# A change to a kernel

A Trainium2 kernel in raw Bass. Each change is traced through the code before it is run; then its result is given, and at the end why.

## The inputs

From the reference program:

~~~python
kernel_name = 'mk_prb_d2_jaxref_r8_d1cbe7'
~~~

The reference program's inputs, by name, type and shape:

~~~text
L0_attn_tokens: float32 [8, 512, 128]
L0_attn_wq: float32 [8, 128, 64]
L0_attn_wk: float32 [8, 128, 64]
L0_attn_wv: float32 [8, 128, 64]
L0_attn_wo: float32 [8, 64, 128]
L0_attn_w_lr: float32 [128, 2]
L0_attn_w_target: float32 [128, 128]
L0_attn_w_gates: float32 [128, 8]
L0_attn_rms_w: float32 [128]
L0_ffn_gate_w: float32 [16, 128]
L0_ffn_gate_bias: float32 [16]
L0_ffn_w1: float32 [16, 64, 128]
L0_ffn_w2: float32 [16, 128, 64]
L0_ffn_w3: float32 [16, 64, 128]
L0_ffn_ws1: float32 [64, 128]
L0_ffn_ws2: float32 [128, 64]
L0_ffn_ws3: float32 [64, 128]
L1_attn_Wq: float32 [128, 128]
L1_attn_Wk: float32 [128, 128]
L1_attn_Wv: float32 [128, 128]
L1_attn_Wo: float32 [128, 128]
L1_ffn_Wqkv: float32 [6, 128, 3072]
L1_ffn_q_scale: float32 [6, 64]
L1_ffn_k_scale: float32 [6, 64]
L1_ffn_Wo: float32 [6, 1024, 128]
L1_ffn_ln_g: float32 [6, 128]
L1_ffn_ln_b: float32 [6, 128]
L1_ffn_W1: float32 [6, 128, 682]
L1_ffn_b1: float32 [6, 682]
L1_ffn_W2: float32 [6, 341, 128]
L1_ffn_b2: float32 [6, 128]
~~~

## The kernel

This version passes the check below. Parts that the changes do not touch are left out, as marked.

~~~python
from contextlib import ExitStack
import numpy as np
import concourse.bass as bass
from concourse import mybir
F32 = mybir.dt.float32
BF16 = mybir.dt.bfloat16
ALU = mybir.AluOpType
ACT = mybir.ActivationFunctionType
AX = mybir.AxisListType
P = 128
D = 128
B, N = 8, 512
T = N // P
NEG = -1.0e30
BANKS, BANK = 8, 512
H0, E0 = 8, 64
PAIRS0 = H0 * E0 // P
EXPERTS, INTER, GROUPS, TOPK, TOPG = 16, 64, 4, 4, 2
CH0 = EXPERTS * INTER // P
# ... lines 20 to 30 left out
class Steps:
    def __init__(self, sem, keys, past=()):
        self.sem, self.keys, self.past = sem, list(keys), set(past)
        self.at = {k: n + 1 for n, k in enumerate(self.keys)}
# ... lines 35 to 37 left out
    def prime(self, eng, but=0):
# ... lines 39 to 41 left out
    def value(self, it, key):
        return (it + 1) * self.n + self.at[key]
    def before(self, it, key):
        return it * self.n + self.at[key]
    def wait(self, eng, it, key):
        if key not in self.past:
            eng.wait_ge(self.sem, self.value(it, key))
    def wait_before(self, eng, it, key):
        if key not in self.past:
            eng.wait_ge(self.sem, self.before(it, key))
    def done(self, ins, key):
        assert self.keys[self.sent % self.n] == key, (key, self.keys[self.sent % self.n])
        self.sent += 1
        ins.then_inc(self.sem, 1)
def settle(eng, passed):
    eng.sem_inc(passed, 1)
class Ring:
    def __init__(self, filled, slots, banks=BANKS):
        self.steps = Steps(filled, [key for key, _ in slots])
        self.banks = banks
# ... lines 62 to 65 left out
    def take(self, pe, it, key):
        n = self.index[key]
        if n >= self.banks:
            for steps, k in self.readers[n - self.banks]:
                steps.wait(pe, it, k)
        else:
            last = max(m for m in range(len(self.readers)) if m % self.banks == n % self.banks)
            for steps, k in self.readers[last]:
                steps.wait_before(pe, it, k)
        return self.bank(key)
# ... lines 76 to 79 left out
        last = max(m for m in range(len(self.readers)) if m % self.banks == n % self.banks)
        return [(steps, steps.at[k]) for steps, k in self.readers[last] if k not in steps.past]
    def take_both(self, pe, it, keys, also=()):
        latest = {}
        for steps, at in [*also, *(one for key in keys for one in self.freed(key))]:
            latest[steps] = max(at, latest.get(steps, at))
        for steps, at in latest.items():
            pe.wait_ge(steps.sem, it * steps.n + at)
        return [self.bank(key) for key in keys]
    def full(self, eng, it, key):
        self.steps.wait(eng, it, key)
        return self.bank(key)
class Chain:
    def __init__(self, eng, sem, n, once=False):
        self.eng, self.sem, self.n, self.sent, self.once = eng, sem, n, 0, once
    def link(self, it, ins):
# ... lines 96 to 101 left out
PARITIES = 2
# ... lines 103 to 106 left out
def score(t):
# ... lines 108 to 130 left out
class Shared:
    def __init__(self, nc, ctx):
        def sb(name, shape, dt=F32):
            return ctx.enter_context(nc.sbuf_tensor(name, shape, dt))
        self.ident = sb("ident", [P, P])
        self.identb = sb("identb", [P, P], BF16)
        self.maskc = sb("maskc", [P, P], BF16)
        self.maskw = sb("maskw", [P, 2, WK], BF16)
        self.eps5 = sb("eps5", [P, 1])
        self.epst = sb("epst", [P, 1])
        self.lnt = sb("lnt", [P, 1])
        self.state = sb("state", [P, B + 1, N + 1])
        self.psum = [ctx.enter_context(nc.psum_tensor(f"psum{b}", [P, BANK], F32)) for b in range(BANKS)]
def routing():
# ... lines 145 to 151 stand in the diff
    out = []
    for n in range(UNITS0 + PV_LAG0):
        if n < UNITS0:
            out.append(("as", n))
        if n - TURN_LAG0 in range(UNITS0):
            out.append(("at", n - TURN_LAG0))
        if n >= PV_LAG0:
            m = n - PV_LAG0
            out.append(("ap", m))
            if m % T == T - 1:
                out.append(("oc", m // T))
        out += extra.get(n, [])
    return out
# ... lines 165 to 172 left out
ROUTE = 13
UNITS0 = PAIRS0 * T
TURN_LAG0, PV_LAG0 = 2, 3
# ... lines 176 to 186 stand in the diff
          + narrow_heads(2, scores_of(3)) + [("bo", 1), ("bn", 3)])
# ... lines 188 to 194 stand in the diff
class Buffers0:
    def __init__(self, nc, ctx):
        def sb(name, shape, dt=F32):
            return ctx.enter_context(nc.sbuf_tensor(name, shape, dt))
        GR = H0 + EXPERTS
        self.maskc_f, self.maskw_f = sb("maskc_f", [P, P]), sb("maskw_f", [P, 2, WK])
        self.wq, self.wk, self.wv = (sb(n, [P, H0 * E0]) for n in ("wq", "wk", "wv"))
        self.wo = sb("wo", [P, PAIRS0, D])
        self.wgr = sb("wgr", [P, GR])
# ... lines 204 to 211 stand in the diff
        self.wv1, self.wo1 = sb("wv1", [P, D]), sb("wo1", [P, D])
        self.xin, self.xr, self.xn, self.tn = (sb(n, [P, T, D]) for n in ("xin", "xr", "xn", "tn"))
        self.stats, self.mv = sb("stats", [P, T, 6]), sb("mv", [P, T, 2])
        self.stats1, self.mv1 = sb("stats1", [P, T, 6]), sb("mv1", [P, T, 2])
        self.lnv, self.rstd, self.ms, self.lnm, self.rrms, self.lnv1, self.rstd1 = (
            sb(n, [P, T]) for n in ("lnv", "rstd", "ms", "lnm", "rrms", "lnv1", "rstd1"))
        self.xnT, self.tT = sb("xnT", [P, N]), sb("tT", [P, N])
        self.egr, self.sig = sb("egr", [P, T, GR]), sb("sig", [P, T, GR])
        self.biased, self.gmax = sb("biased", [P, T, EXPERTS]), sb("gmax", [P, T, GROUPS])
# ... lines 221 to 228 stand in the diff
        self.prob, self.probT = sb("prob", [P, PROBS0, 2, N]), sb("probT", [P, PROBTS0, 2, N])
        self.sums, self.rsum = sb("psums", [P, T, H0]), sb("rsum", [P, T, H0])
        self.gain, self.gT = sb("gain", [P, T, PAIRS0, 32]), sb("gT", [P, N])
        self.oT = sb("oT", [P, PAIRS0, N])
        self.act1, self.hT = sb("act1", [P, 2, N]), sb("hT", [P, CH0 + 1, N])
        self.x1, self.x1n, self.x1T = sb("x1", [P, T, D]), sb("x1n", [P, T, D]), sb("x1T", [P, N])
        self.qz1, self.kz1 = sb("qz1", [P, RANKS, N]), sb("kz1", [P, RANKS, N])
        self.v1a = sb("v1a", [P, T, H1, 32])
        self.nm = sb("nm", [P, 2, T, P])
        self.pb = sb("pb", [P, 2, RANKS, N])
        self.oz, self.rec1, self.on = sb("oz", [P, 2, N]), sb("rec1", [P, RANKS, T, RANKS]), sb("on", [P, T, D])
        self.oT1, self.sumout = sb("oT1", [P, N]), sb("sumout", [P, T, D])
        self.const_loaded, self.const_made, self.passed = (ctx.enter_context(nc.semaphore(n)) for n in
                                                             ("const_loaded", "const_made", "passed0"))
def pass0(nc, io, sh, ctx):
    buf = Buffers0(nc, ctx)
    for order, trips, first, name in ((FIRST, 1, 0, "n"), (HEAD, 1, 0, "h"), (LOOP, B - 1, 1, "m"), (LAST, 1, B, "l")):
        with ExitStack() as inner:
            mixed_layer(nc, io, sh, buf, inner, order, trips, first, name)
def mixed_layer(nc, io, sh, buf, ctx, order, trips, first, name):
    ident, identb, maskc, state, psum = sh.ident, sh.identb, sh.maskc, sh.state, sh.psum
    eps5, epst = sh.eps5, sh.epst
    const_loaded, const_made = buf.const_loaded, buf.const_made
    wq, wk, wv, wo, wgr, rmsw, gbias, w1, w3, w2 = (buf.wq, buf.wk, buf.wv, buf.wo, buf.wgr, buf.rmsw, buf.gbias, buf.w1,
                                                    buf.w3, buf.w2)
    sel, sel0, tie16, tie4, hmq, hmk, kone = buf.sel, buf.sel0, buf.tie16, buf.tie4, buf.hmq, buf.hmk, buf.kone
# ... lines 255 to 261 stand in the diff
    oT1, sumout = buf.oT1, buf.sumout
    gt16 = hT[:, 0:2, :].rearrange("p c n -> p (c n)").rearrange("p (t a b) -> p t a b", t=T, a=EXPERTS)
    eq16 = hT[:, 2:4, :].rearrange("p c n -> p (c n)").rearrange("p (t a b) -> p t a b", t=T, a=EXPERTS)
    GR = H0 + EXPERTS
    has = set(order)
    def sem(what):
        return ctx.enter_context(nc.semaphore(what + "_" + name))
    EVERY = set(FIRST) | set(LOOP)
    def steps(what, step_of):
        found = lambda keys: [x for x in map(step_of, keys) if x is not None]
        keys = found(order)
        return Steps(sem(what) if keys else None, keys, set(found(EVERY)) - set(keys))
    def named(**kinds):
        return lambda key: kinds.get(key[0])
    def placed(*kinds):
        return lambda key: key if key[0] in kinds else None
# ... lines 278 to 281 left out
    def counted(what, kind, n):
        keys, past = each(kind, n)
        return Steps(sem(what) if keys else None, keys, past)
    x_loaded = sem("x_loaded") if ("nx", 0) in has else None
    xr_loaded = sem("xr_loaded") if ("y",) in has else None
    stored = sem("stored") if ("y1",) in has else None
    measured = steps("measured", lambda key: {("nx", 0): "var", ("nx", 1): "ms", ("ln",): "var1"}.get(key))
    normed = steps("normed", lambda key: {("nx", 1): "xn", ("nx", 2): "tn", ("ln",): "x1n"}.get(key))
    moved = steps("moved", named(tt="tT", gr="sig", y="x1", y1="sum", gs="gain"))
    routed = steps("routed", lambda key: "comb" if key == ("rt", ROUTE - 1) else None)
    kspread = steps("kspread", named(k1="k1"))
    maxed = counted("maxed", "as", 2)
    turned_v = steps("turned_v", placed("at"))
# ... lines 295 to 305 stand in the diff
    exped_b = counted("exped_b", "bt", RANKS)
    evicted = steps("evicted", placed("oe", "oc"))
    silued = steps("silued", lambda key: key[1] if key[0] == "h1" else None)
    outs = steps("outs", lambda key: ("oe", key[1]) if key[0] == "bp" and key[2] == T - 1
                 else ("oc", key[1] // T) if key[0] == "ap" and key[1] % T == T - 1 else None)
    link, rlink, passed = sem("link"), sem("rlink"), buf.passed
    def slots_of(key):
        kind, at = key[0], key[1:]
        if kind == "as":
            return [((*key, e), [(exped, (at, e))]) for e in range(2)]
        if kind == "at":
            return [((*key, 0), [(turned_v, key)]), ((*key, 1), [(turned_s, key)])]
# ... lines 318 to 321 left out
        if kind == "ab":
            return [((*key, p), [(gained, (at, p))]) for p in range(PAIRS0)]
        freed = {"tt": (moved, "tT"), "y": (moved, "x1"), "y1": (moved, "sum"), "q1": (qspread, "q1"), "k1": (kspread, "k1"),
# ... lines 325 to 338 stand in the diff
    acc = psum[ACC]
    before_out = {("oe", r): ("oe", r - 1) for r in range(1, RANKS)}
# ... lines 341 to 352 left out
    opening = order is FIRST
# ... lines 354 to 360 left out
    with nc.Block() as block:
        @block.sync
        def _(sp):
            if opening:
                sp.dma_start(xin[:, :, :], io["x"][0:1].rearrange(tokens, p=P)).then_inc(x_loaded, 16)
                for dst, what in loads:
                    sp.dma_start(dst[tuple(slice(None) for _ in dst.shape)], io[what]).then_inc(const_loaded, 16)
                sp.dma_start(wgr[:, 0:H0], io["wgates"]).then_inc(const_loaded, 16)
                sp.dma_start(wgr[:, H0:GR], io["wroute"]).then_inc(const_loaded, 16)
                sp.dma_start(gbias[:, :], io["gbias"].partition_broadcast(P)).then_inc(const_loaded, 16)
                sp.dma_start(tie16[:, :, :], io["tie16"].partition_broadcast(P)).then_inc(const_loaded, 16)
# ... lines 372 to 377 left out
            def body(it, s):
                if ("y",) in has:
                    normed.wait_before(sp, it, "xn")
# ... lines 381 to 383 left out
                    moved.wait_before(sp, it, "x1")
# ... lines 385 to 387 left out
                if ("y1",) in has:
                    moved.wait(sp, it, "sum")
                    settle(sp, passed)
                    done = slice(B - 1, B) if trips == 1 else bass.ds(s - 1, 1)
                    sp.dma_start(io["sums"][done].rearrange(tokens, p=P), sumout[:, :, :]).then_inc(stored, 16)
            each_trip(sp, body)
            if ("y1",) in has:
                sp.wait_ge(stored, 16 * trips + 16)
        @block.gpsimd
        def _(pool):
            if not opening:
                return
            for dst, value in ((eps5[:, :], 1e-5), (epst[:, :], float(np.finfo(np.float32).eps)),
                               (sh.lnt[:, :], LN_TINY_HALF), (v1a[:, :, :, :], 0.0), (nm[:, :, :, :], 0.0),
                               (gain[:, :, :, :], 0.0), (state[:, :, :], 0.0)):
                nc.gpsimd.memset(dst, value).then_inc(const_made, 1)
            pool.wait_ge(const_made, 7)
            nc.gpsimd.memset(v1a[:, :, :, E1:E1 + 1], 1.0).then_inc(const_made, 1)
            pool.wait_ge(const_loaded, ALL_LOADED)
            nc.gpsimd.tensor_copy(identb[:, :], ident[:, :]).then_inc(const_made, 1)
            nc.gpsimd.tensor_copy(maskc[:, :], buf.maskc_f[:, :]).then_inc(const_made, 1)
            nc.gpsimd.tensor_copy(sh.maskw[:, :, :], buf.maskw_f[:, :, :]).then_inc(const_made, 1)
        @block.tensor
        def _(pe):
# ... lines 412 to 418 stand in the diff
                return [psum[b] for b in ring.take_both(pe, it, keys, also)]
            def turn4(it, key, src):
                ps, = take(it, key)
# ... lines 422 to 424 left out
            def product(it, key, lhsT, rhs, m=P):
                ps, = take(it, key)
                ring.steps.done(nc.tensor.matmul(ps[0:m, :], lhsT, rhs, start=True, stop=True), key)
            def free_acc(it, out):
                if out in before_out:
                    evicted.wait(pe, it, before_out[out])
                else:
                    evicted.wait_before(pe, it, ("oc", PAIRS0 - 1))
# ... lines 433 to 458 stand in the diff
                elif kind == "as":
                    p, i, nk = unit(at[0])
                    if i == 0:
                        pe.wait_ge(copied.sem, copied.value(it, ("k", p)))
                        settle(pe, passed)
                    banks = take(it, (*key, 0), (*key, 1))
                    for e in range(2):
                        rows = slice(64 * e, 64 * e + 64)
# ... lines 467 to 471 left out
                elif kind == "at":
                    p, i, nk = unit(at[0])
                    for e in range(2):
                        pe.wait_ge(exped.sem, exped.value(it, (at, e)))
# ... lines 476 to 481 left out
                elif kind == "ap":
# ... lines 483 to 486 left out
                    if at[0] == 0:
                        pe.wait_ge(copied.sem, copied.value(it, ("v", T - 1)))
                        settle(pe, passed)
                    pe.wait_ge(turned_v.sem, turned_v.value(it, ("at", at[0])))
                    pe.wait_ge(turned_s.sem, turned_s.value(it, ("at", at[0])))
# ... lines 492 to 497 left out
                                                    probT[:, at[0] % PROBTS0, e, j * P:(j + 1) * P],
                                                    start=(i == 0 and j == 0), stop=(j == i), skip_group_check=True)
# ... lines 500 to 505 stand in the diff
                elif kind == "ab":
                    pe.wait_ge(copied.sem, copied.value(it, ("ag",)))
                    settle(pe, passed)
                    banks = take(it, *((*key, p) for p in range(PAIRS0)))
                    for p in range(PAIRS0):
# ... lines 511 to 531 stand in the diff
                    settle(pe, passed)
                    ps, = take(it, key)
                    for t in range(T):
# ... lines 535 to 542 left out
                elif kind == "x1t":
                    pe.wait_ge(normed.sem, normed.value(it, "x1n"))
                    settle(pe, passed)
                    turn4(it, key, lambda t: x1n[:, t, :])
                elif kind == "q1":
                    pe.wait_ge(copied.sem, copied.value(it, ("x1t",)))
# ... lines 549 to 558 left out
                elif kind == "bs":
                    r, i = at
                    nk = (i + 1) * P
                    if (r, i) == (0, T - 1):
                        pe.wait_ge(qspread.sem, qspread.value(it, "q1"))
                        pe.wait_ge(kspread.sem, kspread.value(it, "k1"))
                        settle(pe, passed)
                    banks = take(it, *((*key, g) for g in range(RANKS)))
                    for g in range(RANKS):
                        rows = slice(32 * g, 32 * g + 32)
# ... lines 569 to 578 left out
                elif kind == "bt":
# ... lines 580 to 583 left out
                    banks = take(it, *((*key, g) for g in range(RANKS)))
                    for g in range(RANKS):
                        rows = slice(32 * g, 32 * g + 32)
# ... lines 587 to 591 left out
                elif kind == "bp":
# ... lines 593 to 596 left out
                    if at == (0, 0):
                        pe.wait_ge(copied.sem, copied.value(it, ("v1",)))
                        settle(pe, passed)
                    pe.wait_ge(exped_b.sem, exped_b.value(it, (at, RANKS - 1)))
# ... lines 601 to 607 left out
                elif kind == "bo":
                    r = at[0]
                    evicted.wait(pe, it, ("oe", r))
                    settle(pe, passed)
                    turn4(it, key, lambda t: oz[:, r % 2, t * P:(t + 1) * P])
                elif kind == "ot":
                    pe.wait_ge(normed_b.sem, normed_b.value(it, ("bo", RANKS - 1)))
                    settle(pe, passed)
                    turn4(it, key, lambda t: on[:, t, :])
                elif kind == "y1":
                    pe.wait_ge(copied.sem, copied.value(it, ("ot",)))
# ... lines 619 to 624 left out
            def body(it, s):
                for key in order:
                    fill(it, key)
# ... lines 628 to 634 stand in the diff
                act.wait_ge(const_made, ALL_MADE)
            chain = Chain(act, rlink, sum(key in (("nx", 0), ("nx", 1), ("ln",)) for key in order))
            nc.scalar.preload_act_table_set(LN_EXP)
            def full(it, key):
                return psum[ring.full(act, it, key)]
# ... lines 640 to 642 left out
            def read(it, key):
# ... lines 644 to 650 left out
                elif kind == "ln":
                    measured.wait(act, it, "var1")
                    rsqrt(it, "rstd1", rstd1[:, :], lnv1[:, :], mv_of(buf.mv1), 1.0, eps5)
                elif kind == "xt":
# ... lines 655 to 662 stand in the diff
                elif kind == "k":
                    copied.done(nc.scalar.copy(kT[:, at[0], :], full(it, key)[:, :]), key)
                elif kind == "v":
# ... lines 666 to 674 left out
                elif kind == "at":
                    p, i, nk = unit(at[0])
                    turned_s.done(nc.scalar.copy(probT[:, at[0] % PROBTS0, 1, 0:nk], full(it, (*key, 1))[:, 0:nk]), key)
                elif kind == "oc":
                    outs.wait(act, it, key)
# ... lines 680 to 687 stand in the diff
                        gated.wait(act, it, c - 2)
                        settle(act, passed)
# ... lines 690 to 719 left out
        def _(dve):
# ... lines 721 to 723 left out
            if opening:
                dve.wait_ge(const_loaded, ALL_LOADED)
# ... lines 726 to 731 stand in the diff
                for t in range(T):
                    last = V.bn_stats(stats[:, t, :], src[:, t, :])
# ... lines 734 to 738 left out
            def normalize(it, dst, src, mv, scale, key, root, norm):
                measured.wait(dve, it, key)
                rooted.wait(dve, it, root)
# ... lines 742 to 757 left out
            def route(it):
                score = sig[:, :, H0:GR]
# ... lines 760 to 771 left out
                chain.link(it, V.tensor_tensor(by_group(kept), by_group(biased), wide(keep), ALU.mult))
                chain.link(it, V.tensor_tensor(by_group(kept), by_group(kept), wide(pen), ALU.add))
# ... lines 774 to 780 stand in the diff
                if key == ("nx", 0):
# ... lines 782 to 790 stand in the diff
                    for t in range(T):
                        last = V.tensor_tensor_reduce(tn[:, t, :], xn[:, t, :], xn[:, t, :], 1.0, 0.0, ALU.mult, ALU.add,
                                                      ms[:, t:t + 1])
                    measured.done(last, "ms")
                elif key == ("nx", 2):
                    measured.wait(dve, it, "ms")
                    rooted.wait(dve, it, "rrms")
# ... lines 798 to 801 left out
                    moved.done(V.tensor_scalar(tT[:, :], full(it, key)[:, :], rmsw[:, 0:1], None, ALU.mult), "tT")
                elif kind == "gr":
                    copied.wait(dve, it, key)
                    chain.link(it, V.tensor_scalar(sig[:, :, :], egr[:, :, :], 1.0, None, ALU.add))
                    moved.done(V.reciprocal(sig[:, :, :], sig[:, :, :]), "sig")
                elif kind == "rt":
                    if at[0] == 0:
                        moved.wait(dve, it, "sig")
# ... lines 810 to 820 left out
                elif kind == "gs":
                    exped.wait(dve, it, ((UNITS0 - 1,), 1))
# ... lines 823 to 827 left out
                elif kind == "ab":
                    for p in range(PAIRS0):
# ... lines 830 to 849 stand in the diff
                    moved.done(V.tensor_tensor(x1[:, :, :], full(it, key)[:, :].rearrange("p (t d) -> p t d", t=T),
                                               xr[:, :, :], ALU.add), "x1")
                elif kind == "ln":
                    moved.wait_before(dve, it, "x1")
# ... lines 854 to 856 left out
                elif kind == "k1":
# ... lines 858 to 861 left out
                    copied.wait(dve, it, ("x1t",))
# ... lines 863 to 894 left out
def pass1(nc, io, sh, ctx):
    buf = Buffers(nc, ctx)
    transformer(nc, io, sh, buf, ctx, BODY)
    transformer(nc, io, sh, buf, ctx, OF_LAST)
class Buffers:
    def __init__(self, nc, ctx):
        def sb(name, shape, dt=F32):
            return ctx.enter_context(nc.sbuf_tensor(name, shape, dt))
# ... lines 903 to 931 left out
        self.o_loaded, self.ffn_loaded, self.rot_loaded, self.made = (
            ctx.enter_context(nc.semaphore(n)) for n in ("o_loaded", "ffn_loaded", "rot_loaded", "made"))
        self.vmoved = [ctx.enter_context(nc.semaphore(f"vmoved{t}")) for t in range(T)]
def transformer(nc, io, sh, buf, ctx, order):
    last_part = order is OF_LAST
    ident, identb, maskw, state, psum = sh.ident, sh.identb, sh.maskw, sh.state, sh.psum
# ... lines 938 to 944 left out
    def sem(name):
        return ctx.enter_context(nc.semaphore(name + ("_tail" if last_part else "")))
    def steps(name, step_of):
        found = lambda keys: [x for x in map(step_of, keys) if x is not None]
        keys = found(order)
        return Steps(sem(name), keys, set(found(BODY)) - set(keys))
# ... lines 951 to 973 left out
    rooted = steps("rootedl", lambda key: "ffn" if key[0] == "xt" else key[1] if key[0] == "n" else None)
    tcopied = steps("tcopied", place("t"))
    exped = steps("expedl", place("s"))
    turned = steps("turnedl", place("pt"))
    ocopied = steps("ocopied", place("o"))
    affine = steps("affine", last_of("xn", "x2T"))
    gelued = steps("gelued", lambda key: key[1] if key[0] == "gate" else None)
    link, rlink, passed = sem("linkl"), sem("rlinkl"), sem("passedl")
    def readers(key):
        kind, at = key[0], key[1:]
        if kind == "qk":
            return [(squared, at)]
        if kind == "v":
# ... lines 987 to 1006 left out
    ring = Ring(sem("filledl"), [(key, readers(key)) for key in order if key[0] not in ("n", "w", "sa", "oa")])
    def wait_made(steps, eng, it, key, before):
        (steps.wait_before if before else steps.wait)(eng, it, key)
# ... lines 1010 to 1015 left out
    with nc.Block() as block:
        @block.sync
        def _(sp):
# ... lines 1019 to 1061 left out
            with sp.Fori(0, DEPTH) as l:
                it = l * B
                one = bass.ds(l, 1)
# ... lines 1065 to 1146 left out
        def _(pe):
            ring.steps.prime(pe)
            pe.wait_ge(made, 10)
            def score_half(t, banks, pairs):
                last = [None, None]
                for c in pairs:
                    for w in range(4):
                        for p in range(PARITIES):
                            rows = slice(64 * p, 64 * p + 64)
# ... lines 1156 to 1161 left out
            def output_half(t, banks, blocks):
                last = [None, None]
                for k in blocks:
                    for w in range(4):
                        for half in range(2):
                            for p in range(PARITIES):
                                c = 2 * k + half
                                rows = slice(64 * p, 64 * p + 64)
# ... lines 1170 to 1174 left out
            def fill(it, l, s, key):
# ... lines 1176 to 1179 left out
                if kind == "sa":
                    turned_k = (tcopied, tcopied.n + tcopied.at[t, 3])
                    banks = [psum[b] for b in ring.take_both(pe, it, [("s", t, p) for p in range(PARITIES)], [turned_k])]
# ... lines 1183 to 1193 left out
                if kind == "oa":
# ... lines 1195 to 1198 left out
                    banks = [psum[b] for b in ring.take_both(pe, it, [("o", t, p) for p in range(PARITIES)])]
# ... lines 1200 to 1340 left out
        def _(dve):
# ... lines 1342 to 1364 left out
            def read(it, l, s, key):
# ... lines 1366 to 1402 left out
                elif kind == "xt":
# ... lines 1404 to 1411 left out
                    rooted.wait(dve, it, "ffn")
# ... lines 1413 to 1438 left out
def pass2(nc, io, sh, ctx):
    ident, state, psum = sh.ident, sh.state, sh.psum
    def sb(name, shape, dt=F32):
        return ctx.enter_context(nc.sbuf_tensor(name, shape, dt))
    def sem(name):
        return ctx.enter_context(nc.semaphore(name))
    xf, sums, out = sb("xf", [P, N]), sb("sums_in", [P, T, D]), sb("outs", [P, T, D])
    straight, turned, added, loaded, stored, passed = (sem(n) for n in ("straight", "turned", "added", "loaded",
                                                                         "stored2", "passed2"))
    tokens = "s (t p) d -> p (s t) d"
    with nc.Block() as block:
        @block.sync
        def _(sp):
            sp.sem_inc(stored, 16)
            with sp.Fori(0, B) as s:
                sp.wait_ge(added, s + 1)
                settle(sp, passed)
                sp.dma_start(sums[:, :, :], io["sums"][bass.ds(s, 1)].rearrange(tokens, p=P)).then_inc(loaded, 16)
                sp.wait_ge(added, s + 2)
                settle(sp, passed)
                sp.dma_start(io["out"][bass.ds(s, 1)].rearrange(tokens, p=P), out[:, :, :]).then_inc(stored, 16)
            sp.wait_ge(stored, 16 * B + 16)
        @block.scalar
        def _(act):
            with act.Fori(0, B) as s:
                act.wait_ge(turned, s + 1)
                one = bass.ds(s, 1)
                nc.scalar.copy(xf[0:D // 2, :], state[0:D // 2, one, 0:N].rearrange("p s n -> p (s n)"))
                nc.scalar.copy(xf[D // 2:D, :], state[D // 2:D, one, 1:N + 1].rearrange("p s n -> p (s n)")
                               ).then_inc(straight, 1)
        @block.tensor
        def _(pe):
            pe.sem_inc(turned, 1)
            with pe.Fori(0, B) as s:
                pe.wait_ge(straight, s + 1)
                pe.wait_ge(added, s + 1)
                for t in range(T):
                    last = nc.tensor.transpose(psum[0][:, t * P:(t + 1) * P], xf[:, t * P:(t + 1) * P], ident[:, :])
                last.then_inc(turned, 1)
        @block.vector
        def _(dve):
            dve.sem_inc(added, 1)
            with dve.Fori(0, B) as s:
                dve.wait_ge(turned, s + 2)
# ... lines 1483 to 1488 left out
def build(nc, io):
    with ExitStack() as ctx:
        sh = Shared(nc, ctx)
# ... lines 1492 to 1497 left out
def rotary():
# ... lines 1499 to 1506 left out
    scale = base[None, :] ** power[:, None].astype(np.float64)
    scale = np.concatenate([scale, scale], -1)
# ... lines 1509 to 1520 left out
def kernel(**inputs):
    from concourse import bacc
    from concourse.bass_utils import run_bass_kernel_spmd
# ... lines 1524 to 1532 stand in the diff
    gains = (row[:, None] % 32 == 2 * (row[:, None] // 32) + row[None, :] // E0).astype(f)
    earlier = lambda n: np.tril(np.ones((n, n), f), -1)
    flat = lambda w: w.transpose(1, 0, 2).reshape(D, H0 * E0)
# ... lines 1536 to 1566 left out
~~~

## The check

Each version is built for the chip and then run in the instruction-level simulator with its race detector on. The run must end, and the outputs must be finite and agree with the reference within bounds. A version can fail by a data race, a semaphore race, a deadlock, NaN or inf, wrong values, a read of memory that it has not written, or a refusal by the build. The simulator fills memory that was never written with NaN and refuses most reads of bytes that still belong to an earlier tile.

## Change 1, to the kernel above

~~~diff
--- before.py
+++ after.py
@@ -145,7 +145,7 @@
     return [("rt", k) for k in range(ROUTE)]
 def expert_chunks(chunks):
     return [step for c in chunks for step in
-            ([("h1", c), ("h3", c), ("cb", c)] if c < CH0 else [("h1", c), ("h3", c)])]
+            ([("h1", c), ("h3", c), ("g", c - 1)] if c else [("h1", c), ("h3", c)])]
 def projections():
     return [(a, p) for p in range(PAIRS0) for a in "qk"] + [("v", t) for t in range(T)]
 def wide_heads(extra):
@@ -176,11 +176,13 @@
 PROBS0, PROBTS0 = 3, 2
 RANKS = 4
 ACC = BANKS - 1
+QUAD = 4
 SPLIT = {n + 1: [("rt", n)] for n in range(ROUTE)}
-MIXED = [("gs",), ("h1", 0), ("h3", 0), ("ag",), ("ct",), ("cb", 0), ("h1", 1), ("h3", 1), ("cb", 1), ("ab",)]
-EXPERT = MIXED + expert_chunks(range(2, CH0 + 1)) + [("nx", 0), ("nx", 1), ("nx", 2), ("y",)]
-FIRST = [("nx", 0), ("nx", 1), ("nx", 2)]
-HEAD = [("xt",), ("tt",), ("gr",)] + projections() + wide_heads(SPLIT) + EXPERT
+EXPERT = ([("gs",), ("h1", 0), ("h3", 0), ("h1", 1), ("ag",), ("h3", 1), ("cq", 0), ("g", 0), ("ab",)] + [("h1", 2), ("h3", 2), ("g", 1)]
+          + [("cq", 1)] + expert_chunks([3]) + [("nx", 0)] + expert_chunks([4]) + [("nx", 1)] + expert_chunks([5])
+          + [("nx", 2)] + expert_chunks([6, 7, 8]) + [("xt",), ("tt",), ("y",)])
+FIRST = [("nx", 0), ("nx", 1), ("nx", 2), ("xt",), ("tt",)]
+HEAD = [("gr",)] + projections() + wide_heads(SPLIT) + EXPERT
 NARROW_IN = [("x1t",), ("q1",), ("k1",), ("v1",)] + flat(scores_of(0)) + [("bn", 0)]
 NARROW = (narrow_heads(0, scores_of(1)) + [("bn", 1)]
           + narrow_heads(1, scores_of(2)) + [("bo", 0), ("bn", 2)]
@@ -188,7 +190,7 @@
 NARROW_OUT = [("bo", 3), ("ot",), ("y1",)]
 LAST = [("ln",)] + NARROW_IN + NARROW + narrow_heads(3, []) + [("bo", 2)] + NARROW_OUT
 PROJECTED = projections()
-LOOP = ([("xt",), ("tt",), ("gr",), ("ln",)] + PROJECTED[:7] + [("x1t",)] + PROJECTED[7:9] + [("q1",), ("k1",)]
+LOOP = ([("ln",)] + PROJECTED[:6] + [("gr",)] + PROJECTED[6:7] + [("x1t",)] + PROJECTED[7:9] + [("q1",), ("k1",)]
         + PROJECTED[9:10] + [("v1",), ("bs", 0, 3)] + PROJECTED[10:11] + [("bs", 0, 2)] + PROJECTED[11:]
         + [("bs", 0, 1), ("bs", 0, 0), ("bn", 0)] + NARROW + narrow_heads(3, []) + [("bo", 2)]
         + wide_heads({**SPLIT, 1: [("bo", 3), ("rt", 0)], 3: [("ot",), ("rt", 2)], 5: [("y1",), ("rt", 4)]}) + EXPERT)
@@ -204,8 +206,7 @@
         self.rmsw, self.gbias = sb("rmsw", [P, 1]), sb("gbias", [P, EXPERTS])
         self.w1, self.w3 = sb("w1", [P, (EXPERTS + 1) * INTER]), sb("w3", [P, (EXPERTS + 1) * INTER])
         self.w2 = sb("w2", [P, CH0 + 1, D])
-        self.sel = sb("sel", [EXPERTS, CH0, P])
-        self.sel0 = sb("sel0", [P, P])
+        self.sel, self.sel0 = sb("sel", [P, CH0 // QUAD, P]), sb("sel0", [P, P])
         self.tie16, self.tie4 = sb("tie16", [P, EXPERTS, EXPERTS]), sb("tie4", [P, GROUPS, GROUPS])
         self.hmq, self.hmk, self.kone = sb("hmq", [P, RANKS]), sb("hmk", [P, RANKS]), sb("kone", [P, RANKS])
         self.wq1, self.wk1 = sb("wq1", [P, D]), sb("wk1", [P, D])
@@ -221,8 +222,7 @@
         self.gt4, self.eq4 = sb("gt4", [P, T, GROUPS, GROUPS]), sb("eq4", [P, T, GROUPS, GROUPS])
         self.rank4, self.keep, self.pen = (sb(n, [P, T, GROUPS]) for n in ("rank4", "keep", "pen"))
         self.kept = sb("kept", [P, T, EXPERTS])
-        self.rank16, self.comb = sb("rank16", [P, T, EXPERTS]), sb("comb", [P, T, EXPERTS])
-        self.combT = sb("combT", [EXPERTS, N])
+        self.rank16 = sb("rank16", [P, T, EXPERTS])
         self.qT, self.kT = sb("qT", [P, PAIRS0, N]), sb("kT", [P, PAIRS0, N])
         self.v = sb("v", [P, T, H0 * E0])
         self.negmax = sb("negmax", [P, UNITS0, 2])
@@ -255,7 +255,7 @@
     wq1, wk1, wv1, wo1, xin, xr, xn, tn = buf.wq1, buf.wk1, buf.wv1, buf.wo1, buf.xin, buf.xr, buf.xn, buf.tn
     lnv, rstd, ms, lnm, rrms, lnv1, rstd1 = buf.lnv, buf.rstd, buf.ms, buf.lnm, buf.rrms, buf.lnv1, buf.rstd1
     xnT, tT, egr, sig, biased, gmax, gt4, eq4 = buf.xnT, buf.tT, buf.egr, buf.sig, buf.biased, buf.gmax, buf.gt4, buf.eq4
-    rank4, keep, pen, kept, rank16, comb, combT = buf.rank4, buf.keep, buf.pen, buf.kept, buf.rank16, buf.comb, buf.combT
+    rank4, keep, pen, kept, rank16 = buf.rank4, buf.keep, buf.pen, buf.kept, buf.rank16
     qT, kT, v, negmax, prob, probT, sums, rsum = buf.qT, buf.kT, buf.v, buf.negmax, buf.prob, buf.probT, buf.sums, buf.rsum
     gain, gT, oT, act1, hT, x1, x1n, x1T = buf.gain, buf.gT, buf.oT, buf.act1, buf.hT, buf.x1, buf.x1n, buf.x1T
     qz1, kz1, v1a, nm, pb, oz, rec1, on = buf.qz1, buf.kz1, buf.v1a, buf.nm, buf.pb, buf.oz, buf.rec1, buf.on
@@ -295,11 +295,12 @@
     maxed_b = counted("maxed_b", "bs", RANKS)
     augmented = steps("augmented", placed("bn"))
     normed_b = steps("normed_b", placed("bo"))
-    multiplied = steps("multiplied", lambda key: key if key[0] == "cb" else None)
-    gated = steps("gated", lambda key: key[1] if key[0] == "cb" or key == ("h3", CH0) else None)
+    multiplied = steps("multiplied", lambda key: key[1] if key[0] == "h3" and key[1] < CH0 else None)
+    gated = steps("gated", lambda key: key[1] if key[0] == "g" or key == ("h3", CH0) else None)
     gained = counted("gained", "ab", PAIRS0)
     rooted = steps("rooted", lambda key: {("nx", 0): "rstd", ("nx", 1): "rrms", ("ln",): "rstd1"}.get(key))
-    copied = steps("copied", placed("xt", "gr", "q", "k", "v", "x1t", "v1", "ot", "ag", "ct"))
+    copied = steps("copied", placed("xt", "gr", "q", "k", "v", "x1t", "v1", "ot", "ag"))
+    spread = counted("spread", "cq", QUAD)
     qspread = steps("qspread", named(q1="q1"))
     exped = counted("exped", "as", 2)
     turned_s = steps("turned_s", placed("at"))
@@ -325,14 +326,14 @@
                  "bn": (augmented, key), "bo": (normed_b, key)}
         if kind in freed:
             return [(key, [freed[kind]])]
-        if kind in ("xt", "gr", "q", "k", "v", "x1t", "v1", "ot", "ag", "ct"):
+        if kind == "cq":
+            return [((*key, b), [(spread, (at, b))]) for b in range(QUAD)]
+        if kind in ("xt", "gr", "q", "k", "v", "x1t", "v1", "ot", "ag"):
             return [(key, [(copied, key)])]
         if kind == "h1":
             return [(key, [(silued, at[0])])]
         if kind == "h3":
-            return [(key, [(multiplied, ("cb", at[0])) if at[0] < CH0 else (gated, CH0)])]
-        if kind == "cb":
-            return [(key, [(gated, at[0])])]
+            return [(key, [(multiplied, at[0]) if at[0] < CH0 else (gated, CH0)])]
         return []
     slots = [slot for key in order for slot in slots_of(key)]
     ring = Ring(sem("filled"), slots, BANKS - 1) if slots else None
@@ -412,7 +413,6 @@
             if opening:
                 pe.wait_ge(const_loaded, ALL_LOADED)
                 pe.wait_ge(const_made, ALL_MADE)
-                return
             ring.steps.prime(pe)
             outs.prime(pe)
             def take(it, *keys, also=()):
@@ -433,26 +433,24 @@
             def fill(it, key):
                 kind, at = key[0], key[1:]
                 if kind == "xt":
-                    normed.wait_before(pe, it, "xn")
+                    pe.wait_ge(normed.sem, normed.value(it, "xn"))
                     settle(pe, passed)
                     turn4(it, key, lambda t: xn[:, t, :])
                 elif kind == "tt":
-                    normed.wait_before(pe, it, "tn")
+                    pe.wait_ge(normed.sem, normed.value(it, "tn"))
                     settle(pe, passed)
                     turn4(it, key, lambda t: tn[:, t, :])
                 elif kind == "gr":
-                    pe.wait_ge(copied.sem, copied.value(it, ("xt",)))
-                    pe.wait_ge(moved.sem, moved.value(it, "tT"))
-                    settle(pe, passed)
-                    ps, = take(it, key)
+                    ps, = take(it, key, also=[(copied, copied.at["xt",])])
                     for t in range(T):
-                        nc.tensor.matmul(ps[:, t * GR:t * GR + H0], tT[:, t * P:(t + 1) * P], wgr[:, 0:H0],
-                                         start=True, stop=True)
-                        last = nc.tensor.matmul(ps[:, t * GR + H0:(t + 1) * GR], xnT[:, t * P:(t + 1) * P], wgr[:, H0:GR],
+                        last = nc.tensor.matmul(ps[:, t * GR:(t + 1) * GR], xnT[:, t * P:(t + 1) * P], wgr[:, :],
                                                 start=True, stop=True)
                     ring.steps.done(last, key)
                 elif kind in ("q", "k"):
                     w = wq if kind == "q" else wk
+                    if key == PROJECTED[0]:
+                        pe.wait_ge(moved.sem, moved.before(it, "tT"))
+                        settle(pe, passed)
                     product(it, key, w[:, at[0] * P:(at[0] + 1) * P], tT[:, :])
                 elif kind == "v":
                     product(it, key, tT[:, at[0] * P:(at[0] + 1) * P], wv[:, :])
@@ -500,6 +498,7 @@
                     if i == T - 1:
                         outs.done(last, ("oc", p))
                 elif kind == "ag":
+                    pe.wait_ge(routed.sem, routed.value(it, "comb"))
                     pe.wait_ge(moved.sem, moved.value(it, "gain"))
                     settle(pe, passed)
                     turn4(it, key, lambda t: gain[:, t, :, :].rearrange("p b h -> p (b h)"))
@@ -511,21 +510,18 @@
                         rows = slice(32 * p, 32 * p + 32)
                         ring.steps.done(nc.tensor.matmul(banks[p][:, :], sel0[rows, :], gT[rows, :], start=True, stop=True),
                                         (*key, p))
-                elif kind == "ct":
-                    pe.wait_ge(routed.sem, routed.value(it, "comb"))
-                    settle(pe, passed)
-                    ps, = take(it, key)
-                    for t in range(T):
-                        last = nc.tensor.transpose(ps[0:EXPERTS, t * P:(t + 1) * P], comb[:, t, :], ident[:, :])
-                    ring.steps.done(last, key)
                 elif kind in ("h1", "h3"):
                     c, m = at[0], chunk(at[0])
                     product(it, key, (w1 if kind == "h1" else w3)[:, c * P:c * P + m], xnT[:, :], m)
-                elif kind == "cb":
+                elif kind == "cq":
                     if at[0] == 0:
-                        pe.wait_ge(copied.sem, copied.value(it, ("ct",)))
+                        pe.wait_ge(copied.sem, copied.value(it, ("ag",)))
                         settle(pe, passed)
-                    product(it, key, sel[:, at[0], :], combT[:, :])
+                    banks = take(it, *((*key, b) for b in range(QUAD)))
+                    for b in range(QUAD):
+                        rows = slice(32 * b, 32 * b + 32)
+                        ring.steps.done(nc.tensor.matmul(banks[b][:, :], sel[rows, at[0], :], gT[rows, :], start=True, stop=True),
+                                        (*key, b))
                 elif kind == "y":
                     pe.wait_ge(gained.sem, gained.value(it, ((), PAIRS0 - 1)))
                     pe.wait_ge(gated.sem, gated.value(it, CH0))
@@ -628,7 +624,7 @@
             each_trip(pe, body)
         @block.scalar
         def _(act):
-            for one in (rooted, copied, qspread, exped, turned_s, exped_b, evicted, silued):
+            for one in (rooted, copied, spread, qspread, exped, turned_s, exped_b, evicted, silued):
                 one.prime(act)
             if opening:
                 act.wait_ge(const_loaded, ALL_LOADED)
@@ -655,8 +651,11 @@
                     copied.done(nc.scalar.copy(xnT[:, :], full(it, key)[:, :]), key)
                 elif kind == "gr":
                     ps = full(it, key)
-                    copied.done(nc.scalar.activation(egr[:, :, :], ps[:, 0:T * GR].rearrange("p (t c) -> p t c", t=T),
-                                                     ACT.Exp, scale=-1.0), key)
+                    raw = ps[:, 0:T * GR].rearrange("p (t c) -> p t c", t=T)
+                    rooted.wait_before(act, it, "rrms")
+                    for t in range(T):
+                        nc.scalar.activation(egr[:, t, 0:H0], raw[:, t, 0:H0], ACT.Exp, scale=rrms[:, t:t + 1])
+                    copied.done(nc.scalar.activation(egr[:, :, H0:GR], raw[:, :, H0:GR], ACT.Exp), key)
                 elif kind == "q":
                     copied.done(nc.scalar.activation(qT[:, at[0], :], full(it, key)[:, :], ACT.Copy,
                                                      scale=float(E0) ** -0.5), key)
@@ -680,8 +679,9 @@
                     evicted.done(nc.scalar.copy(oT[:, at[0], :], acc[:, :]), key)
                 elif kind == "ag":
                     copied.done(nc.scalar.copy(gT[:, :], full(it, key)[:, :]), key)
-                elif kind == "ct":
-                    copied.done(nc.scalar.copy(combT[:, :], full(it, key)[0:EXPERTS, :]), key)
+                elif kind == "cq":
+                    for b in range(QUAD):
+                        spread.done(nc.scalar.copy(hT[:, QUAD * at[0] + b, :], full(it, (*key, b))[:, :]), (at, b))
                 elif kind == "h1":
                     c, m = at[0], chunk(at[0])
                     if c >= 2:
@@ -726,6 +726,9 @@
                 dve.wait_ge(const_made, ALL_MADE)
             chain = Chain(dve, link, LINKS0[name])
             V = nc.vector
+            if opening:
+                V.tensor_scalar(wgr[:, 0:H0], wgr[:, 0:H0], rmsw[:, 0:1], -1.0, ALU.mult, ALU.mult)
+                V.tensor_scalar(wgr[:, H0:GR], wgr[:, H0:GR], -1.0, None, ALU.mult)
             def full(it, key):
                 return psum[ring.full(dve, it, key)]
             def moments(it, src, stats, mv, key):
@@ -774,7 +777,9 @@
                 yield
                 yield from rank(it, kept[:, :, :], gt16, eq16, tie16, rank16, EXPERTS)
                 chain.link(it, V.tensor_scalar(rank16[:, :, :], rank16[:, :, :], float(TOPK), None, ALU.is_lt))
-                routed.done(V.tensor_tensor(comb[:, :, :], rank16[:, :, :], score, ALU.mult), "comb")
+                quads = [P, T, QUAD, EXPERTS]
+                routed.done(V.tensor_tensor(gain[:, :, :, H0:GR], rank16[:, :, :].unsqueeze(2).to_broadcast(quads),
+                                            score.unsqueeze(2).to_broadcast(quads), ALU.mult), "comb")
             pieces = {}
             def work(it, s, key):
                 kind, at = key[0], key[1:]
@@ -782,9 +787,8 @@
                     dve.wait_ge(x_loaded, (it + 1) * 16)
                     moments(it, xin, buf.stats, buf.mv, "var")
                 elif key == ("nx", 1):
-                    if ring is not None:
-                        ring.steps.wait(dve, it, ("tt",))
-                        settle(dve, passed)
+                    ring.steps.wait_before(dve, it, ("tt",))
+                    settle(dve, passed)
                     normalize(it, xn, xin, buf.mv, rstd, "var", "rstd", "xn")
                     normed.wait(dve, it, "xn")
                     settle(dve, passed)
@@ -830,20 +834,22 @@
                         evicted.wait(dve, it, ("oc", p))
                         settle(dve, passed)
                         gained.done(V.tensor_tensor(oT[:, p, :], full(it, (*key, p))[:, :], oT[:, p, :], ALU.mult), (at, p))
-                elif kind == "cb":
-                    c = at[0]
-                    silued.wait(dve, it, c)
-                    settle(dve, passed)
-                    ps = full(it, ("h3", c))
-                    multiplied.done(V.tensor_tensor(act1[:, c % 2, :], ps[:, :], act1[:, c % 2, :], ALU.mult), key)
-                    multiplied.wait(dve, it, key)
-                    settle(dve, passed)
-                    gated.done(V.tensor_tensor(hT[:, c, :], full(it, key)[:, :], act1[:, c % 2, :], ALU.mult), c)
                 elif key == ("h3", CH0):
                     m = chunk(CH0)
                     silued.wait(dve, it, CH0)
                     settle(dve, passed)
                     gated.done(V.tensor_tensor(hT[0:m, CH0, :], full(it, key)[0:m, :], act1[0:m, CH0 % 2, :], ALU.mult), CH0)
+                elif kind == "h3":
+                    c = at[0]
+                    silued.wait(dve, it, c)
+                    settle(dve, passed)
+                    multiplied.done(V.tensor_tensor(act1[:, c % 2, :], full(it, key)[:, :], act1[:, c % 2, :], ALU.mult), c)
+                elif kind == "g":
+                    c = at[0]
+                    spread.wait(dve, it, ((c // QUAD,), c % QUAD))
+                    multiplied.wait(dve, it, c)
+                    settle(dve, passed)
+                    gated.done(V.tensor_tensor(hT[:, c, :], hT[:, c, :], act1[:, c % 2, :], ALU.mult), c)
                 elif kind == "y":
                     dve.wait_ge(xr_loaded, (it + 1) * 16)
                     settle(dve, passed)
@@ -1524,9 +1530,10 @@
     a = {k: np.asarray(v) for k, v in inputs.items()}
     f = np.float32
     causal, window = masks()
-    pick = np.zeros((EXPERTS, CH0, P), f)
+    pick = np.zeros((P, CH0 // QUAD, P), f)
     for e in range(EXPERTS):
-        pick[e, e // 2, (e % 2) * INTER:(e % 2 + 1) * INTER] = 1.0
+        u, b = divmod(e // 2, QUAD)
+        pick[32 * b + H0 + e, u, (e % 2) * INTER:(e % 2 + 1) * INTER] = 1.0
     row = np.arange(P)
     ranked = (row[:, None] // E1 % RANKS == np.arange(RANKS)[None, :]).astype(f)
     ones = (row[:, None] % 32 == E1 * ((np.arange(RANKS)[None, :] + 1) % RANKS)).astype(f)
~~~

### Trace

1. The diff, hunk by hunk.
- `expert_chunks`: each chunk is now `h1 c, h3 c, g c-1`.
- `EXPERT`, `FIRST`, `HEAD`, `LOOP`: `xt` and `tt` move to the trip's end, and `FIRST` gains them. `cq` and `g` replace `ct` and `cb`.
- Buffers: `sel` becomes [P, 2, P]; `comb` and `combT` go.
- Semaphores: `multiplied` is keyed by `h3`, `gated` by `g` or `("h3", CH0)`, and `spread` is new.
- Ring: `cq` takes four slots freed by `spread`.
- PE: `gr` is one merged matmul per t; `xt`, `tt` and `q` change their waits; `cq` reads `gT`.
- ACT: `gr` scales by `rrms`; `cq` copies into `hT`.
- DVE: `wgr` is scaled in place; `comb` goes into `gain[..., 8:24]`; `h3` and `g` multiply in place.
- Host: `pick` is laid out by quadrant.

2. `FIRST` with PE's `return` removed. The ring has the two slots `xt` and `tt`. `ring.steps.prime(pe)` now runs, and DVE's `ring.steps.wait_before(dve, it, ("tt",))` at trip 0 asks for `at` = 2, which equals `n`. The body of `prime` is left out; the name and the use of `before` suggest it supplies `n`. PE then waits `normed.value(it, "xn")`, which DVE supplies in the same block. This start is consistent.

3. Are `gr` and `q` ordered after the writers of `xnT` and `tT`? In the loop both are written at the end of the previous trip. `gr` takes `also=[(copied, copied.at["xt",])]`, giving `it*n + at`, the previous trip's copy. The first projection waits `moved.before(it, "tT")`. On the other side, `xt` and `tt` come after every reader on PE, and the TensorE page of the Trainium skill states that MATMULs start and complete in program order. ACT and DVE write only after `filled`. Both directions are covered.

4. Arithmetic of `gr`. DVE makes `wgr[:, 0:H0]` = -rmsw·w and negates the rest, after `ALL_LOADED`. PE reads `wgr` first in `HEAD`, a later block. Tokens are on partitions in the result, so `scale=rrms[:, t:t + 1]` is a per-token scalar, and exp(rrms·(-xn·rmsw·w)) is the old exp of the negated gate. `rooted.wait_before(act, it, "rrms")` covers the previous value; ACT overwrites `rrms` later, behind the `chain.link` wait in `rsqrt`. The values agree.

5. `gain` and `gT`. `comb` fills columns 8:24 of each of four 32-column blocks, so after `ag`, row 32b+8+e of `gT` holds expert e. `pick` sets row `32*b + H0 + e` with `u, b = divmod(e // 2, 4)`. For e = 11, e//2 = 5, u = 1, b = 1: row 51, columns 64:128, read by `sel[32:64, 1, :]` against `gT[32:64, :]` into `hT[:, 5, :]`, which is chunk 5. `sel0` is nonzero only where row%32 is below 8, so `ab` ignores the new columns. PE waits for both `routed` "comb" and `moved` "gain" before `ag`. The three tensor_tensor operands have three free dimensions (4, 4, 16). The lines of `gs` that write `gain` are left out, though the memset zeroes the whole buffer first.

6. Could `cq` wedge the ring of seven banks? Before `cq 0` come `h1 0, h3 0, h1 1, ag, h3 1`. Slot `cq 0,3` needs the bank of `h3 0`, freed by `multiplied` 0, which DVE does after `gs`. `ab` 0 to 3 need `h1 1`, `ag`, `h3 1` and `cq 0,0`: silued 1, copied, multiplied 1, spread. DVE does `h3 1` before `g 0`, and ACT copies `cq 0` without any wait on DVE. `cq 1` needs `cq 0,3` and `ab` 0 to 2, all earlier. No cycle appears.

7. `act1` has two halves. ACT's `h1 c` waits `gated` c-2: `h1 2` on `g 0`, `h1 3` on `g 1`, `h1 6` on `g 4` (whose `spread` is from `cq 1`, earlier on ACT), `h1 8` on `g 6`. Each `g` stands before that `h1` in the order. `hT` chunks 0 to 3 also serve as `gt16` and `eq16`, but `cq 0` follows `ag`, which waits for `comb`, after all ranking. These reuses are ordered.

8. Does `y` wait for every writer of `hT`? Its wait is `pe.wait_ge(gated.sem, gated.value(it, CH0))`, with `CH0` = 16·64/128 = 8. The `gated` keys follow the order list. The tail from `expert_chunks([6, 7, 8])` is `h1 6, h3 6, g 5, h1 7, h3 7, g 6, h1 8, h3 8, g 7`. So the keys are 0, 1, 2, 3, 4, 5, 6, 8, 7, giving `at[8]` = 8 and `at[7]` = 9, with n = 9. In `HEAD`, trip 0, `y` waits for 9 + 8 = 17. The increment from `g 7` is the eighteenth.
The assert in `done` accepts this, because DVE issues `("h3", CH0)` and then `g 7` in that very order. Previously the chunk-8 step was last, so its count implied all the others.

9. Is `g 7` ordered before `y` some other way? The context after the `gated` wait goes straight to `settle(pe, passed)` and `take(it, key)`. The slots before `y`, backward, are `tt, xt, h3 8, h1 8, h3 7, h1 7, h3 6`; the seventh back is `h3 6`, freed by `multiplied` 6. For `tt` the seventh back is `h1 6` (silued 6), and for `xt` it is `g`-free as well: `h3 5`, multiplied 5. The waits of `xt` and `tt` on `normed` concern `nx 1` and `nx 2`, before chunk 6. `gained` belongs to `ab`, earlier still. DVE's read of `tt` follows `g 7`, but PE waits on nothing from that read before `y`.

10. What is then unordered: DVE's `V.tensor_tensor(hT[:, c, :], hT[:, c, :], act1[:, c % 2, :], ALU.mult)` with c = 7, against PE's `y` matmuls reading `hT` chunk 7 as one of the CH0+1 chunks. The `y` matmul lines are left out, but `y` is what waits for `gated`, and `w2` has CH0+1 chunks. At 17 PE may start `y` while `g 7` is only starting on DVE. ACT's `spread` copy of chunk 7 is ordered earlier, so the stale bytes would be finite routing weights rather than NaN.

11. Weighing. Spaces, shapes, banks and the other waits hold on the printed lines. The missing order between `g 7` and `y` exists in `HEAD` and in each loop trip, whatever the timing. The race detector should report it before any output comparison; wrong values would be the secondary symptom. The forecast is a data race on `hT[:, 7, :]`.

Verdict before the run: it fails with a data race (chance of passing: 4 in 100).

### Result

The version failed with a data race.

~~~text
RaceCondition: Single-core race (core 0)
READ(hT) without proper synchronization with prior op WRITE(hT) which is DVE instruction #142, but this READ is only synchronized with DVE instructions through #141.
Prior Instruction I-1323 : DVE TensorTensor out=[dt.float32@hT_set+3584:[[4608, 128], [1, 512]]] in=[dt.float32@hT_set+3584:[[4608, 128], [1, 512]], dt.float32@act1_set+512:[[1024, 128], [1, 512]]] op=AluOpType.mult  update:S[gated_h]++1
Current Instruction I-747 :  PE Matmult out=[dt.float32@psum5_set:[[512, 128], [1, 128]]] in=[dt.float32@w2_set+896:[[1152, 128], [1, 128]], dt.float32@hT_set+3584:[[4608, 128], [1, 128]]] start_tensor_calc=False stop_tensor_calc=False tile_size=(128, 128) tile_position=(0, 0) 
~~~

## Trying a fix

Steps 8 to 10 of the trace found this fault. DVE instruction #142, I-1323, is `g 7`: `hT_set+3584` is chunk 7, and it updates `gated_h`. PE's I-747 is the `y` matmul on that chunk, synchronized only through #141. The wait must count key `CH0 - 1`, the last increment.

~~~diff
--- before.py
+++ after.py
@@ -525,5 +525,5 @@
                 elif kind == "y":
                     pe.wait_ge(gained.sem, gained.value(it, ((), PAIRS0 - 1)))
-                    pe.wait_ge(gated.sem, gated.value(it, CH0))
+                    pe.wait_ge(gated.sem, gated.value(it, CH0 - 1))
                     settle(pe, passed)
                     ps, = take(it, key)
~~~

At trip 0 `y` now waits for 9 + 9 = 18, so `g 7` and, before it in DVE order, `("h3", CH0)` are both counted. No deadlock follows: `g 7` needs only `spread` and `multiplied` of chunk 7, filled before `y`. The slot of `("h3", CH0)` is still rightly freed at key `CH0`. The first run stopped in `HEAD`, so a race in `LOOP` or wrong values could still be hidden; the printed waits there appear consistent. Chance of passing: 86 in 100.

The patched version stopped with an error in the simulator.

~~~text
RuntimeError: Attempt to update semaphore #111 stored2 but uncleared and last updated by filled_n
~~~

### A second try, on top of the first

The race of the first try is gone, and a fault that it hid shows. Pass 2's `stored2` received number 111, last updated by `filled_n` of `FIRST` and never cleared. `HEAD` did not take that number at once, so freed numbers likely return only after the fresh ones run out. The change spends five more: `filled_n`, `copied_n` and `moved_n`, because `FIRST` gained `xt` and `tt`, and `spread` in `HEAD` and in `LOOP`. The stack frees last-entered first, so `filled_n` is likely the first number reused; then `stored2` and `passed2` are the two over. A repair that saves numbers must save two. `spread` and `copied` are both incremented by ACT alone, in order, and their priming line is printed; one semaphore per layer can count both.

~~~diff
--- before.py
+++ after.py
@@ -300,6 +300,11 @@
     gained = counted("gained", "ab", PAIRS0)
     rooted = steps("rooted", lambda key: {("nx", 0): "rstd", ("nx", 1): "rrms", ("ln",): "rstd1"}.get(key))
-    copied = steps("copied", placed("xt", "gr", "q", "k", "v", "x1t", "v1", "ot", "ag"))
-    spread = counted("spread", "cq", QUAD)
+    def copies(keys):
+        return [one for key in keys for one in
+                ([(key[1:], b) for b in range(QUAD)] if key[0] == "cq" else
+                 [key] if key[0] in ("xt", "gr", "q", "k", "v", "x1t", "v1", "ot", "ag") else [])]
+    copy_keys = copies(order)
+    copied = Steps(sem("copied") if copy_keys else None, copy_keys, set(copies(EVERY)) - set(copy_keys))
+    spread = copied
     qspread = steps("qspread", named(q1="q1"))
     exped = counted("exped", "as", 2)
@@ -625,5 +630,5 @@
         @block.scalar
         def _(act):
-            for one in (rooted, copied, spread, qspread, exped, turned_s, exped_b, evicted, silued):
+            for one in (rooted, copied, qspread, exped, turned_s, exped_b, evicted, silued):
                 one.prime(act)
             if opening:
~~~

Two numbers are saved, one in `HEAD` and one in `LOOP`, so `stored2` and `passed2` should get fresh ones. The keys `((u,), b)` collide with no other key of `copied`, each is done where `cq` stands in the order, and ACT's single order keeps every wait meaningful without a new cycle. The total is inferred from the reuse, with no spare number; an unprinted semaphore could upset it. Output values have not yet been compared either, which is the remaining risk. Chance of passing: 77 in 100.

The patched version passed the check.

The run confirms that both messages are gone and the outputs agree in the simulator; the patched version was not run on a chip. It cures both faults, keeping the whole change except a separate count for `spread`; ACT makes both sorts of copy in order, so a wait on the joint count asks for no later copy than before. The total, the order of reuse and the absence of a spare number are guesses at unprinted allocation. `transformer` takes `passed` twice, another place to save.

## Why change 1 failed

The rule comes from the code and the first message: a count wait covers only the increments up to its number. In the original kernel chunk 8 was the last `gated` key, so waiting for it implied every chunk. A chip could be harmed too: the Trainium skill's big-picture page says the engines run independently and unsynchronised access to the same memory is a real hazard. Whether the timing there would expose stale data is not run.

The runs showed a second fault. Pass 2 counts from zero: `dve.wait_ge(turned, s + 2)` and its fellows take no base. Such a semaphore needs a number that nothing has incremented since it was last cleared, and leaving a `with` block does not clear it. The skill's front page gives 256 semaphores per NeuronCore. The original kernel passed, so its reuse, if any, met no uncleared number; each new name drew on that margin.

The trace in hindsight. The verdict was right, and for the race by the real cause; steps 8 and 9 decided it. A recount of the slots of `HEAD` puts `y` at index 110, and 110 mod 7 = 5, the `psum5` of the message.

Step 2, and the base of 9 in step 8, rest on the left-out body of `prime`; the synchronised-through-#141 message and the first patched run fit that base. Step 10 inferred the unprinted `y` matmul, and the message confirms its read of chunk 7.

Step 11 says that the other waits hold. They did, but no step counted semaphores: step 1 notes that `spread` is new, and step 2 that `FIRST` gains a ring, without asking what the new names cost. The race stopped the run before that fault could show. The passing run of the patched version agrees with the trace's reading of the start, the ring and the `gr` scaling. The race in `LOOP` trips was not seen by itself: the message names `gated_h` only, and the patched wait serves both orders.

To carry over. When a reordered step list numbers a semaphore's increments, recount the position of the key that a consumer waits for, and check that every producer of the consumed buffer stands at or before it, or is ordered before the consumer in another way. A key that used to be last does not cover a producer that is now placed after it. Count the semaphores that a change adds as well, in every block that gains a step: a number that comes round again uncleared can break a later pass that the change never touched.
